# A change to a kernel

A Trainium2 kernel in raw Bass. Each change is traced through the code before it is run; then its result is given, and at the end why.

## The inputs

From the reference program:

~~~python
kernel_name = 'mk_macaron_d1_jaxref_r4_9c28f5'
_drawn_inputs = setup_inputs
def setup_inputs(seed: int=0):
    np.random.seed(seed)
    _w = jnp.asarray
    def _L0_attn_setup():
        import jax, jax.numpy as jnp
        import numpy as np
        E = 256
        HID = 256
        H = 16
        D = HID // H
        ROPE_BASE = 10000.0
        def _rope(t):
            S = t.shape[2]
            inv_freq = 1.0 / ROPE_BASE ** (jnp.arange(0, D, 2, dtype=jnp.float32) / D)
            ang = jnp.arange(S, dtype=jnp.float32)[:, None] * inv_freq[None, :]
            cos, sin = (jnp.cos(ang), jnp.sin(ang))
            t1, t2 = (t[..., 0::2], t[..., 1::2])
            r1 = t1 * cos - t2 * sin
            r2 = t1 * sin + t2 * cos
            return jnp.stack([r1, r2], axis=-1).reshape(t.shape).astype(t.dtype)
        key = jax.random.key(seed)
        ks = jax.random.split(key, 7)
        sc_in = 1.0 / np.sqrt(E)
        sc_hid = 1.0 / np.sqrt(HID)
        return {'x': jax.random.normal(ks[0], (2, 512, E), dtype=jnp.float32), 'Wq': jax.random.normal(ks[1], (HID, E), dtype=jnp.float32) * sc_in, 'Wk': jax.random.normal(ks[2], (HID, E), dtype=jnp.float32) * sc_in, 'Wv': jax.random.normal(ks[3], (HID, E), dtype=jnp.float32) * sc_in, 'bv': jax.random.normal(ks[4], (HID,), dtype=jnp.float32) * sc_in, 'Wo': jax.random.normal(ks[5], (E, HID), dtype=jnp.float32) * sc_hid, 'bo': jax.random.normal(ks[6], (E,), dtype=jnp.float32) * sc_hid}
    _L0_attn_in = _L0_attn_setup()
    def _L0_ffn_setup():
        import jax, jax.numpy as jnp
        import numpy as np
        import math
        BETA = 0.9
        THRESHOLD = 1.0
        NUM_STEPS = 5
        ALPHA = 2.0
        @jax.custom_vjp
        def spike_fn(u):
            return (u > 0).astype(u.dtype)
        def _spike_fwd(u):
            return (spike_fn(u), u)
        def _spike_bwd(u, g):
            s = jnp.pi / 2.0 * ALPHA * u
            return (g * (ALPHA / 2.0) / (1.0 + s * s),)
        spike_fn.defvjp(_spike_fwd, _spike_bwd)
        key = jax.random.key(seed)
        k1, k2, k3 = jax.random.split(key, 3)
        n_embd = 256
        x = jax.random.normal(k1, (4, 512, n_embd), dtype=jnp.float32)
        W_fc = jax.random.normal(k2, (4 * n_embd, n_embd), dtype=jnp.float32) / math.sqrt(n_embd)
        W_proj = jax.random.normal(k3, (n_embd, 4 * n_embd), dtype=jnp.float32) / math.sqrt(4 * n_embd)
        return {'x': x, 'W_fc': W_fc, 'W_proj': W_proj}
    _L0_ffn_in = _L0_ffn_setup()
    _d = {'L0_attn_x': _L0_attn_in['x'], 'L0_attn_Wq': _L0_attn_in['Wq'], 'L0_attn_Wk': _L0_attn_in['Wk'], 'L0_attn_Wv': _L0_attn_in['Wv'], 'L0_attn_bv': _L0_attn_in['bv'], 'L0_attn_Wo': _L0_attn_in['Wo'], 'L0_attn_bo': _L0_attn_in['bo'], 'L0_ffn_W_fc': _L0_ffn_in['W_fc'], 'L0_ffn_W_proj': _L0_ffn_in['W_proj']}
    _x0 = _d['L0_attn_x']
    _d['L0_attn_x'] = jax.random.normal(jax.random.fold_in(jax.random.key(seed), 1), (2, 2048, 256), dtype=_x0.dtype)
    del _x0
    return _d
def setup_inputs(seed=0):
    import zlib
    import numpy as np
    out = dict(_drawn_inputs(seed))
    spreads = {}
    factors = {}
    for name, (base, spread) in spreads.items():
        noise = np.random.default_rng([zlib.crc32(name.encode()), seed]).standard_normal(out[name].shape)
        drawn = base * np.exp(spread * noise) if base else spread * noise
        out[name] = jnp.asarray(drawn.astype(out[name].dtype))
    for name, factor in factors.items():
        out[name] = (out[name] * factor).astype(out[name].dtype)
    return out
~~~

## The kernel

This version passes the check below. Parts that the changes do not touch are left out, as marked.

~~~python
import numpy as np
import concourse.bass as bass
from concourse import mybir
from contextlib import ExitStack
F32 = mybir.dt.float32
F32R = mybir.dt.float32r
BF16 = mybir.dt.bfloat16
ALU = mybir.AluOpType
ACT = mybir.ActivationFunctionType
AX = mybir.AxisListType
P = 128
E = 256
EC = E // P
F = 1024
FC = F // P
B = 2
S = 2048
TOK = B * S
CH = 512
T = CH // P
NC = TOK // CH
H = 16
D = 16
G = 4
NG = H // G
EPS = 1e-5
BETA = 0.9
THRESHOLD = 1.0
STEPS = 5
HB = 4
LAG = 3
QS, KS = (0, 0, 1), (0, 1, 0)
NT = len(QS)
KR = NT * D
NEG = -3.0e38
def spikes_of(y):
    one, beta, y = np.float32(THRESHOLD), np.float32(BETA), np.float32(y)
    mem, n = np.float32(0.0), 0
    for _ in range(STEPS):
        mem = np.float32(np.float32(beta * mem) + y) - (one if mem > one else np.float32(0.0))
        n += int(mem > one)
    return n
def spike_levels():
    levels = []
    for k in range(1, STEPS + 1):
        low, high = (int(np.array(v, np.float32).view(np.int32)) for v in (0.0, 8.0 * THRESHOLD))
        while high - low > 1:
            mid = (low + high) // 2
            if spikes_of(np.array(mid, np.int32).view(np.float32)) >= k:
                high = mid
            else:
                low = mid
        levels.append(float(np.array(high, np.int32).view(np.float32)))
    return levels
LEVELS = spike_levels()
def ffn_phase(nc, first, src, dst, w, io, shared):
    tag = "a" if first else "c"
    with ExitStack() as ctx:
        def sb(name, shape, dt=F32):
            return ctx.enter_context(nc.sbuf_tensor(f"{name}_{tag}", shape, dt))
        def pb(name, shape, dt=F32):
            return ctx.enter_context(nc.psum_tensor(f"{name}_{tag}", shape, dt))
        def sem(name):
            return ctx.enter_context(nc.semaphore(f"{name}_{tag}"))
        PN = 3 * E if first else E
# ... lines 66 to 72 left out
        LN = 2 * T if first else T
# ... lines 74 to 104 left out
        else:
            names += ["a_in", "a_T", "a_hi", "a_evac", "o_done", "xb_done", "x2_done", "x2_out"]
        s = {n: sem(n) for n in names}
        passed_dve = sem("passed_dve")
        CONSTS = 16 * (1 if first else 2)
        def rows(ap, c):
            return ap[bass.ds(c * CH, CH), :].rearrange("(t p) e -> p t e", p=P)
        def wait(eng, name, value):
            if not isinstance(value, int) or value > 0:
                eng.wait_ge(s[name], value)
        def pipeline(body):
            for n in range(NC + (3 if first else 2)):
                body(n, lambda k: 0 <= n - k < NC)
        def columns(q):
            if not first:
                return 0, T
            return (0 if q <= NC - 1 else T), (2 * T if q >= 3 else T)
        def columns_before(q):
            return sum(hi - lo for lo, hi in map(columns, range(q)))
# ... lines 124 to 126 left out
            def load_weight(i):
                name, st, _, _ = split[i]
                sp.dma_start(st.rearrange("p (c n) -> p c n", n=w[name].shape[1]),
                             w[name].rearrange("(c p) n -> p c n", p=P)).then_inc(s["w_in_" + name], 16)
# ... lines 131 to 144 left out
            def load_x(c):
                wait(sp, "pre_norm" if first else "xb_done", c)
                sp.dma_start(xin[:, :, :], rows(src, c)).then_inc(s["x_in"], 16)
            def load_attn(c):
                wait(sp, "a_T", c)
                sp.dma_start(ain[:, :, :], rows(io["attn"], c)).then_inc(s["a_in"], 16)
            def load_rest(c):
                wait(sp, "sum_done", c)
                if not first:
                    wait(sp, "x2_out", 16 * (c + 1))
                sp.dma_start(xres[:, :, :], rows(src if first else io["x2"], c)).then_inc(s["res_in"], 16)
            def store_sum(c):
                wait(sp, "sum_done", c + 1)
                sp.dma_start(rows(dst, c), xsum[:, :, :]).then_inc(s["sum_out"], 16)
            def store_x2(c):
                wait(sp, "x2_done", c + 1)
                sp.dma_start(rows(io["x2"], c), x2[:, :, :]).then_inc(s["x2_out"], 16)
            def store_v(c):
                wait(sp, "v_evac", c + 1)
                sp.dma_start(rows(io["v"], c), v[:, :, :]).then_inc(s["v_out"], 16)
            def store_parts(c, x):
                wait(sp, "part_lo", 2 * c + x + 1)
                for a, tile in enumerate((qk_hi, qk_lo)):
                    for ab in range(2):
                        out = io["qkT"][a, x].rearrange("(h ab i) t -> ab h i t", h=H, ab=2)
                        sp.dma_start(out[ab, :, :, c * CH:(c + 1) * CH], tile[:, x, ab, :].bitcast(F32))\
                          .then_inc(s[f"qk_out{x}"], 16)
# ... lines 172 to 211 left out
            def std(q):
                lo, hi = columns(q)
                wait(act, "var", q + 1)
                act.activation(ln[:, 1, lo:hi], ln[:, 0, lo:hi], ACT.Sqrt).then_inc(s["std"], 1)
            def high(which, c, hi, bank=tps):
                wait(act, which + "_T", c + 1)
                if which == "mid":
                    wait(act, "proj_done", 3 * c)
                act.activation(hi[:, :, :], bank[:, :, :], ACT.Copy).then_inc(s[which + "_hi"], 1)
            def v_evac(c):
                wait(act, "proj_done", 3 * c + 3)
                wait(act, "v_out", 16 * c)
                act.activation(v[:, :, :], gps[:, :, :].rearrange("p g (t e) -> p (g t) e", e=E), ACT.Copy)\
                    .then_inc(s["v_evac"], 1)
            def part_high(c, x):
                wait(act, "rot_done", 4 * c + 2 * x + 2)
                wait(act, f"qk_out{x}", 64 * c)
                act.activation(qk_hi[:, x, :, :], rot[:, x, :, :], ACT.Copy).then_inc(s["part_hi"], 1)
# ... lines 230 to 278 left out
            def norm_stats(x, c0):
                for t in range(T):
                    dve.bn_stats(stats[:, c0 + t, :], x[:, t, :]).then_inc(s["stats"], 1)
            def norm_var(q):
                lo, hi = columns(q)
                wait(dve, "stats", columns_before(q + 1))
                dve.sem_inc(passed_dve, 1)
                for t in range(lo, hi):
                    dve.bn_aggr(mv[:, t, :], stats[:, t, :]).then_inc(s["aggr"], 1)
                wait(dve, "aggr", columns_before(q + 1))
                dve.tensor_scalar(ln[:, 0, lo:hi], mv[:, lo:hi, 1], EPS, None, ALU.add).then_inc(s["var"], 1)
# ... lines 290 to 302 left out
            def norm(which, c, q, x, o, c0):
                wait(dve, "rstd", q + 1)
                wait(dve, which + "_T", c)
                for t in range(T):
                    last = dve.tensor_scalar(o[:, t, :], x[:, t, :], mv[:, c0 + t, 0:1], ln[:, 3, c0 + t:c0 + t + 1],
                                             ALU.subtract, ALU.mult)
                last.then_inc(s[which + "_norm"], 1)
            def low(which, c, hi, lo, bank=tps):
                wait(dve, which + "_hi", c + 1)
                dve.tensor_tensor(lo[:, :, :], bank[:, :, :], hi[:, :, :].bitcast(F32), ALU.subtract)\
                   .then_inc(s[which + "_evac"], 1)
            def spikes(c, k):
                if k == 0:
                    wait(dve, "y_evac", c + 1)
                    wait(dve, "sum_done", c)
                    dve.tensor_scalar(count[:, :], y[:, :], LEVELS[0], None, ALU.is_ge).then_inc(s["spike"], 1)
                else:
                    wait(dve, "spike", STEPS * c + k)
                    dve.scalar_tensor_tensor(out=count[:, :], in0=y[:, :], scalar=LEVELS[k], in1=count[:, :],
                                             op0=ALU.is_ge, op1=ALU.add).then_inc(s["spike"], 1)
            def sum_(c):
                wait(dve, "spike", STEPS * (c + 1))
                wait(dve, "res_in", 16 * (c + 1))
                wait(dve, "sum_out", 16 * c)
                dve.scalar_tensor_tensor(out=xsum[:, :, :].rearrange("p t e -> p (t e)"), in0=count[:, :],
                                         scalar=0.5 / STEPS, in1=xres[:, :, :].rearrange("p t e -> p (t e)"),
                                         op0=ALU.mult, op1=ALU.add).then_inc(s["sum_done"], 1)
            def attn_sum(c):
                wait(dve, "o_done", c + 1)
                wait(dve, "xb_done", c + 1)
                wait(dve, "x2_out", 16 * c)
                dve.tensor_tensor(x2[:, :, :].rearrange("p t e -> p (t e)"), gps[:, :, :].rearrange("p g n -> p (g n)"),
                                  xb[:, :, :].rearrange("p t e -> p (t e)"), ALU.add).then_inc(s["x2_done"], 1)
                wait(dve, "x2_done", c + 1)
            def turn_pair(c, x):
                wait(dve, "proj_done", 3 * c + x + 1)
                wait(dve, "rot_done", 4 * c + 2 * x)
                if c == 0 and x == 0:
                    wait(dve, "table_in", 16)
                    wait(dve, "w_lo", 3)
                t0 = c * CH % S
                for m in range(2):
                    dve.tensor_tensor(turned[:, m], gps[:, :, :], table[:, m:m + 2, t0:t0 + CH], ALU.mult)\
                       .then_inc(s["turn_done"], 1)
# ... lines 347 to 382 left out
                            if has(-1) or has(2):
                                norm_var(it + 1)
                        if f == 0 and has(3):
                            turn_pair(it - 3, 0)
                        if f == 2 and (has(-1) or has(2)):
                            norm_scale(it + 1)
                    elif has(-1):
                        if f == 2:
                            norm_stats(x2, 0)
                            norm_var(it + 1)
                        if f == 4:
                            norm_scale(it + 1)
                            norm("pre", it + 1, it + 1, x2, xn, 0)
            def split_low(i):
                _, st, hi, lo = split[i]
                dve.wait_ge(s["w_hi"], i + 1)
                dve.tensor_tensor(lo[:, :, :].rearrange("p c n -> p (c n)"), st,
                                  hi[:, :, :].rearrange("p c n -> p (c n)").bitcast(F32), ALU.subtract)\
                   .then_inc(s["w_lo"], 1)
            if first:
                wait(dve, "x_in", 16)
                norm_stats(xin, 0)
                norm_var(0)
                split_low(0)
                norm_scale(0)
                norm("pre", 0, 0, xin, xn, 0)
            else:
                split_low(0)
                low("a", 0, mT_hi, mT_lo, gps)
                attn_sum(0)
                norm_stats(x2, 0)
                norm_var(0)
                norm_scale(0)
                norm("pre", 0, 0, x2, xn, 0)
                low("a", 1, mT_hi, mT_lo, gps)
            low("pre", 0, xT_hi, xT_lo)
            if first:
                split_low(1)
                split_low(2)
            pipeline(body)
        @block.gpsimd
        def _(pool):
            def rotate(c, x):
                n = 4 * c + 2 * x
                wait(pool, "turn_done", n + 2)
                wait(pool, "part_hi", 2 * (c - 1) + x + 1)
                wait(pool, "part_lo", 2 * (c - 1) + x + 1)
                for m, op in enumerate((ALU.subtract, ALU.add)):
                    pool.tensor_tensor(rot[:, x, m, :], turned[:, m, 0, :], turned[:, m, 1, :], op)\
                        .then_inc(s["rot_done"], 1)
                wait(pool, "part_hi", 2 * c + x + 1)
                wait(pool, "rot_done", n + 2)
                wait(pool, f"qk_out{x}", 64 * c)
                pool.tensor_tensor(qk_lo[:, x, :, :], rot[:, x, :, :], qk_hi[:, x, :, :].bitcast(F32), ALU.subtract)\
                    .then_inc(s["part_lo"], 1)
            def add_bias(c):
                wait(pool, "x_in", 16 * (c + 1))
                wait(pool, "x2_done", c)
                pool.tensor_tensor(xb[:, :, :], xin[:, :, :], bias[:, :].unsqueeze(1).broadcast_to([P, T, E]), ALU.add)\
                    .then_inc(s["xb_done"], 1)
            wait(pool, "const_in", CONSTS)
            if first:
                wait(pool, "w_lo", 3)
                for c in range(NC):
                    for x in range(2):
                        rotate(c, x)
            else:
                for c in range(NC):
                    add_bias(c)
        @block.tensor
        def _(pe):
            def up(it, f):
                n = it * FC + f
                if f == 0:
                    wait(pe, "pre_evac", it + 1)
                wait(pe, "relu_done", n - 1)
                for i, (wt, x, c) in enumerate([(a, b, c) for c in range(EC) for a, b in
                                                ((up_hi, xT_hi), (up_hi, xT_lo), (up_lo, xT_hi))]):
                    last = pe.matmul(ups[:, f % 2, :], wt[:, c, f * P:(f + 1) * P], x[:, c, :],
                                     start=(i == 0), stop=(i == 3 * EC - 1))
                last.then_inc(s["up_done"], 1)
            def down(it, f):
                if f == 0:
                    wait(pe, "y_evac", it)
                    if first and isinstance(it, int) and it == 0:
                        wait(pe, "w_lo", 2)
                wait(pe, "lo_done", it * FC + f + 1)
                for t in range(T):
                    for i, (wt, h) in enumerate(((down_hi, h_hi), (down_lo, h_hi), (down_hi, h_lo))):
                        last = pe.matmul(yps[:, t, :], h[:, f % HB, t * P:(t + 1) * P], wt[:, f, :],
                                         start=(f == 0 and i == 0 and t % 2 == 0), stop=(f == FC - 1 and i == 2),
                                         skip_group_check=True)
                last.then_inc(s["down_done"], 1)
            def turn(x, done, bank=tps):
                for t in range(T):
                    for c in range(EC):
                        last = pe.transpose(bank[:, c, t * P:(t + 1) * P], x[:, t, c * P:(c + 1) * P], ident[:, :])
                last.then_inc(s[done], 1)
            def project(out, t, c0, c1):
                for i, (wt, x, c) in enumerate([(a, b, c) for c in range(EC) for a, b in
                                                ((proj_hi, mT_hi), (proj_hi, mT_lo), (proj_lo, mT_hi))]):
                    last = pe.matmul(out, x[:, c, t * P:(t + 1) * P], wt[:, c, c0:c1],
                                     start=(i == 0), stop=(i == 3 * EC - 1))
                return last
            def project_pair(c, x):
                if x == 0:
                    wait(pe, "mid_evac", c + 1)
                    wait(pe, "v_evac", c)
                else:
                    wait(pe, "turn_done", 4 * c + 2)
                for ab in range(2):
                    n0 = (2 * x + ab) * P
                    for i, (wt, x_, k) in enumerate([(a, b, k) for k in range(EC) for a, b in
                                                     ((proj_hi, mT_hi), (proj_hi, mT_lo), (proj_lo, mT_hi))]):
                        last = pe.matmul(gps[:, ab, :], wt[:, k, n0:n0 + P], x_[:, k, :],
                                         start=(i == 0), stop=(i == 3 * EC - 1))
                last.then_inc(s["proj_done"], 1)
            def project_v(c):
                wait(pe, "turn_done", 4 * c + 4)
                for t in range(T):
                    last = project(gps[:, t // 2, (t % 2) * E:(t % 2 + 1) * E], t, 2 * E, 3 * E)
                last.then_inc(s["proj_done"], 1)
            def attn_turn(c):
                wait(pe, "a_in", 16 * (c + 1))
                wait(pe, "x2_done", c)
                turn(ain, "a_T", gps)
            def attn_out(c):
                wait(pe, "a_evac", c + 1)
                for t in range(T):
                    last = project(gps[:, t // 2, (t % 2) * E:(t % 2 + 1) * E], t, 0, E)
                last.then_inc(s["o_done"], 1)
            def body(it, has):
                for f in range(FC):
                    if f > 0 and has(0):
                        up(it, f)
                    if not first and f == 1 and has(-1):
                        attn_out(it + 1)
                    k = 0 if f >= LAG else 1
                    if has(k):
                        down(it - k, (f - LAG) % FC)
                    if first and f == 2 and has(3):
                        project_pair(it - 3, 1)
                    if first and f == 4 and has(3):
                        project_v(it - 3)
                    if first and f == 5 and has(2):
                        wait(pe, "mid_norm", it - 1)
                        turn(xm, "mid_T")
                    if first and f == 7 and has(2):
                        project_pair(it - 2, 0)
                    if f == 6 and has(-1):
                        if first and has(2):
                            wait(pe, "mid_evac", it - 1)
                        wait(pe, "pre_norm", it + 2)
                        turn(xn, "pre_T")
                    if f == 0 and has(0):
                        up(it, 0)
                    if not first and f == 5 and has(-2):
                        attn_turn(it + 2)
            wait(pe, "const_in", CONSTS)
            if not first:
                attn_turn(0)
                wait(pe, "w_lo", 1)
                attn_out(0)
                attn_turn(1)
            wait(pe, "pre_norm", 1)
            turn(xn, "pre_T")
            if first:
                wait(pe, "w_lo", 1)
            pipeline(body)
def attention_phase(nc, w, io):
    with ExitStack() as ctx:
        def sb(name, shape, dt=F32):
            return ctx.enter_context(nc.sbuf_tensor(name, shape, dt))
        def pb(name, shape, dt=F32):
            return ctx.enter_context(nc.psum_tensor(name, shape, dt))
        def sem(name):
            return ctx.enter_context(nc.semaphore(name))
        KB = S // P
        NJ = S // CH
        GROUPS = B * NG
        BLOCKS = NJ * (NJ + 1) * T // 2
        PBUF = 4
        MB = 3
        VW = 32
        HR = P // 2
        qT = [sb(f"qT{p}", [P, NJ, G // 2, CH], F32R) for p in range(2)]
        kT = [sb(f"kT{p}", [P, G // 2, S], F32R) for p in range(2)]
        v_in = [sb(f"v_in{p}", [P, KB, G * D]) for p in range(2)]
        v_w = [sb(f"v_w{p}", [P, KB, G, VW]) for p in range(2)]
        probs = sb("probs", [P, PBUF, G, CH])
        ident = sb("ident_b", [P, P])
        bias = sb("bias_b", [P, E])
        mask = sb("mask_b", [P, CH])
        masked = sb("masked", [P, MB, CH])
        maxes = sb("maxes", [P, 2, 2, G // 2, T, NJ])
        negmax = sb("negmax", [P, G * T])
        negparts = sb("negparts", [P, 2, G * T])
        shiftT = sb("shiftT", [2 * G * T, P])
        osum = sb("osum", [P, CH])
        denom = sb("denom", [P, T * G])
        att = sb("att", [P, T, G * D])
        s_ps = [pb(f"s_ps{p}", [P, 2, CH]) for p in range(2)]
        m_ps = pb("m_ps", [P, MB, CH])
        o_ps = pb("o_ps", [P, CH])
        const_in, mask_ok, bias_in, v_ones = (sem(n) for n in ("const_in_b", "mask_ok", "bias_in", "v_ones"))
        ones_ok = [sem(f"ones_ok{p}") for p in range(2)]
        qk_in = [sem(f"qk_in{p}") for p in range(2)]
        vs_in = [sem(f"vs_in{p}") for p in range(2)]
        v_ready, s_done, exp_done, diag_done, pv_done = (sem(n) for n in (
            "v_ready", "s_done", "exp_done", "diag_done", "pv_done"))
        max_done, max_read, neg_step, shift_in = (sem(n) for n in ("max_done", "max_read", "neg_step", "shift_in"))
        o_read, denom_done, att_out = (sem(n) for n in ("o_read", "denom_done", "att_out"))
        def block_no(n, j, b):
            return BLOCKS * n + 2 * j * (j + 1) + b
        def step_no(n, j):
            return NJ * n + j
        UNITS = [(j, t, hp, par, k, CH if k < j else P * (t + 1))
                 for j in range(NJ) for t in range(T) for hp in range(G // 2) for k in range(j + 1) for par in range(2)]
        MAX_FROM, MAX_TO, SUM = -20, 20, 3
        def place_units():
            cost = [u[5] + 110 for u in UNITS]
            room = []
            for s in range(MAX_FROM, MAX_TO):
                j, b = [(j, b) for j in range(NJ) for b in range(T * j + T)][s % BLOCKS]
                room.append(1 + T - max(0, b - T * j))
            slots, done, full, u = {}, 0, 0, 0
            for s, r in zip(range(MAX_FROM, MAX_TO), room):
                full += r * sum(cost) / sum(room)
                slots[s] = []
                while u < len(UNITS) and (done + cost[u] / 2 <= full):
                    slots[s].append(u)
                    done += cost[u]
                    u += 1
            assert u == len(UNITS)
            return slots
        def ring_order():
            unit_slots, order = place_units(), []
            for g in range(MAX_FROM, BLOCKS * GROUPS):
                for n in range(GROUPS):
                    order += [(g, ("unit", n, u)) for u in unit_slots.get(g - BLOCKS * n, [])]
                order += [(g, ("sums", n, j)) for n in range(GROUPS) for j in range(NJ) if block_no(n, j + 1, SUM) == g
                          or j == NJ - 1 and block_no(n + 1, 0, SUM) == g]
            order.append((BLOCKS * GROUPS, ("sums", GROUPS - 1, NJ - 1)))
            for n in range(GROUPS):
                for j in range(NJ):
                    last = max(i for i, (_, e) in enumerate(order) if e[0] == "unit" and e[1] == n and UNITS[e[2]][0] == j)
                    after = [i for i, (_, e) in enumerate(order) if i > last and e[0] == "unit"][:4]
                    at = after[-1] if after else last
                    order.insert(at + 1, (order[at][0], ("shift", n, j)))
            return order
        ORDER = ring_order()
        ITEM = {e: i for i, (_, e) in enumerate(ORDER)}
        ITEMS = {}
        for g, e in ORDER:
            ITEMS.setdefault(g, []).append(e)
        LAST_UNIT = {(e[1], UNITS[e[2]][0]): e for _, e in ORDER if e[0] == "unit"}
        TERMS = [(m, x, par) for m in range(NT) for x in range(2) for par in range(2)]
        LOADS, SHIFTS = 16 * NT * (2 + G) + 32, 16 * 4
        def wait(eng, sem, value):
            if value > 0:
                eng.wait_ge(sem, value)
        def place(n):
            return (n // NG) * S, n % NG
        def steps():
            return [(n, j) for n in range(GROUPS) for j in range(NJ)]
        block = ctx.enter_context(nc.Block())
        @block.sync
        def _(sp):
            def load(n, m, x, par):
                tok, group = place(n)
                p = n % 2
                rows = slice(HR * par + D * m, HR * par + D * (m + 1))
                heads = io["qkT"][(KS if x else QS)[m], x].rearrange("(g hp par d) t -> g par d hp t", g=NG, hp=G // 2, par=2)
                if x:
                    sp.dma_start(kT[p][rows, :, :].bitcast(F32), heads[group, par, :, :, tok:tok + S]).then_inc(qk_in[p], 16)
                else:
                    for hp in range(G // 2):
                        sp.dma_start(qT[p][rows, :, hp, :].bitcast(F32), heads[group, par, :, hp, tok:tok + S]
                                     .rearrange("d (j c) -> d j c", c=CH)).then_inc(qk_in[p], 16)
            def load_rest(n):
                tok, group = place(n)
                p = n % 2
                for par in range(2):
                    r0 = HR * par + KR
                    sp.dma_start(qT[p][r0:r0 + 2, :, :, :].bitcast(F32), qT[p][r0 + 2:r0 + 4, :, :, :].bitcast(F32))\
                      .then_inc(qk_in[p], 16)
                sp.dma_start(v_in[p][:, :, :], io["v"][tok:tok + S, group * G * D:(group + 1) * G * D]
                             .rearrange("(k p) n -> p k n", p=P)).then_inc(vs_in[p], 16)
            def shift(n, j):
                sp.wait_ge(max_read, ITEM["shift", n, j] + 1)
                for a in range(2):
                    for par in range(2):
                        row, c0 = HR * par + KR + a, G * T * a + G * T // 2 * par
                        out = qT[n % 2][row:row + 1, j, :, :].rearrange("o h (t q) -> o (h t) q", t=T)
                        sp.dma_start(out.bitcast(F32), shiftT[c0:c0 + G * T // 2, :]).then_inc(shift_in, 16)
            def store(n, j):
                tok, group = place(n)
                sp.wait_ge(max_read, ITEM["sums", n, j] + 1)
                sp.dma_start(io["attn"][tok + j * CH:tok + (j + 1) * CH, group * G * D:(group + 1) * G * D]
                             .rearrange("(t p) n -> p t n", p=P), att[:, :, :]).then_inc(att_out, 16)
            def moves(g):
                for what, n, j in ITEMS.get(g, []):
                    if what == "shift":
                        shift(n, j)
                    elif what == "sums":
                        store(n, j)
            sp.dma_start(ident[:, :], w["ident"]).then_inc(const_in, 16)
            sp.wait_ge(mask_ok, 1)
            sp.dma_start(mask[:, CH - P:CH], w["mask"]).then_inc(const_in, 16)
            sp.dma_start(bias[:, :], w["bv"].partition_broadcast(P)).then_inc(bias_in, 16)
            sp.wait_ge(ones_ok[0], 4)
            for term in TERMS:
                load(0, *term)
            load_rest(0)
            for g in range(MAX_FROM, 0):
                moves(g)
            sp.wait_ge(ones_ok[1], 4)
            for n in range(GROUPS):
                for x in range(BLOCKS):
                    if n + 1 < GROUPS:
                        if x == 0:
                            wait(sp, s_done, 2 * block_no(n, 0, 0))
                            wait(sp, v_ready, n)
                            load_rest(n + 1)
                        if x < len(TERMS):
                            load(n + 1, *TERMS[x])
                    moves(BLOCKS * n + x)
            moves(BLOCKS * GROUPS)
            sp.wait_ge(att_out, 16 * NJ * GROUPS)
        @block.gpsimd
        def _(pool):
            for par in range(2):
                pool.memset(qT[0][HR * par + HR // 2:HR * (par + 1), :, :, :].bitcast(F32), 0.0).then_inc(ones_ok[0], 1)
            for par in range(2):
                pool.memset(qT[1][HR * par + HR // 2:HR * (par + 1), :, :, :].bitcast(F32), 0.0).then_inc(ones_ok[1], 1)
            for par in range(2):
                pool.memset(kT[1][HR * par + HR // 2:HR * (par + 1), :, :].bitcast(F32), 1.0).then_inc(ones_ok[1], 1)
            pool.wait_ge(ones_ok[1], 4)
            for p in range(2):
                pool.memset(v_w[p][:, :, :, :], 0.0).then_inc(v_ones, 1)
                pool.wait_ge(v_ones, 2 * p + 1)
                pool.memset(v_w[p][:, :, :, D:D + 1], 1.0).then_inc(v_ones, 1)
                pool.wait_ge(v_ones, 2 * p + 2)
            def widen(n):
                _, group = place(n)
                pool.wait_ge(vs_in[n % 2], 16 * (n // 2 + 1))
                pool.tensor_tensor(v_w[n % 2][:, :, :, 0:D],
                                   v_in[n % 2][:, :, :].rearrange("p k (h d) -> p k h d", d=D),
                                   bias[:, group * G * D:(group + 1) * G * D].rearrange("p (h d) -> p h d", d=D).unsqueeze(1)
                                   .broadcast_to([P, KB, G, D]), ALU.add).then_inc(v_ready, 1)
            pool.wait_ge(bias_in, 16)
            widen(0)
            for n, j in steps():
                for a in range(T):
                    b = T * j + a
                    pool.wait_ge(exp_done, 2 * (block_no(n, j, b) + 1))
                    tile = probs[:, b % PBUF, :, P * a:P * (a + 1)]
                    pool.affine_select(out=tile, in_=tile, compare_op=ALU.is_ge, fill=0.0, base=0,
                                       pattern=[[0, G], [1, P]], channel_multiplier=-1).then_inc(diag_done, 1)
                if j == 1 and n + 1 < GROUPS:
                    widen(n + 1)
        @block.scalar
        def _(act):
            def read_sum(n, j):
                act.wait_ge(pv_done, block_no(n, j, T * j + T))
                if (n, j) != (0, 0):
                    act.wait_ge(max_done, ITEM["sums", (NJ * n + j - 1) // NJ, (j - 1) % NJ] + 1)
                act.activation(osum[:, :], o_ps[:, :], ACT.Copy).then_inc(o_read, 1)
            before = None
            for n, j in steps():
                for b in range(T * j + T):
                    off = max(0, b - T * j) * P
                    blk = block_no(n, j, b)
                    wait(act, pv_done, blk - PBUF + 1)
                    for hp in range(2):
                        act.wait_ge(s_done, 2 * blk + hp + 1)
                        act.activation(probs[:, b % PBUF, 2 * hp:2 * hp + 2, off:CH], s_ps[hp][:, :, off:CH], ACT.Exp,
                                       scale=D ** -0.5).then_inc(exp_done, 1)
                    if b == 1 and before:
                        read_sum(*before)
                before = (n, j)
            read_sum(*before)
        @block.vector
        def _(dve):
            def unit(e):
                j, t, hp, par, k, width = UNITS[e[2]]
                i = ITEM[e]
                dve.wait_ge(max_done, i + 1)
                out = maxes[:, j % 2, par, hp, t, k:k + 1]
                if k < j:
                    dve.tensor_reduce(out, m_ps[:, i % MB, 0:width], AX.X, ALU.max).then_inc(max_read, 1)
                else:
                    dve.tensor_tensor_reduce(masked[:, i % MB, 0:width], m_ps[:, i % MB, 0:width], mask[:, CH - width:CH], 1.0, NEG,
                                             ALU.add, ALU.max, out).then_inc(max_read, 1)
            def negate(n, j, k):
                t = step_no(n, j)
                if k == 0:
                    dve.wait_ge(max_read, ITEM[LAST_UNIT[n, j]] + 1)
                    dve.tensor_reduce(negmax[:, :], maxes[:, j % 2, :, :, :, 0:j + 1].rearrange("p a h t k -> p (a h t) k"), AX.X,
                                      ALU.max, negate=True).then_inc(neg_step, 1)
                elif k == 1:
                    dve.wait_ge(neg_step, 3 * t + 1)
                    if t:
                        dve.wait_ge(max_done, ITEM["shift", (t - 1) // NJ, (t - 1) % NJ] + 1)
                    dve.tensor_copy(negparts[:, 0, :].bitcast(F32R), negmax[:, :]).then_inc(neg_step, 1)
                else:
                    dve.wait_ge(neg_step, 3 * t + 2)
                    dve.tensor_tensor(negparts[:, 1, :].bitcast(F32R), negmax[:, :], negparts[:, 0, :], ALU.subtract)\
                       .then_inc(neg_step, 1)
            def shift_out(e):
                i = ITEM[e]
                dve.wait_ge(max_done, i + 1)
                wait(dve, shift_in, SHIFTS * step_no(e[1], e[2]))
                dve.tensor_copy(shiftT[:, :], m_ps[0:2 * G * T, i % MB, 0:P]).then_inc(max_read, 1)
            def normalise(e):
                t, i = step_no(e[1], e[2]), ITEM[e]
                dve.wait_ge(max_done, i + 1)
                if e[1] == GROUPS - 1 and e[2] == NJ - 1:
                    dve.wait_ge(max_read, i)
                sums = m_ps[:, i % MB, :].rearrange("p (g w) -> p g w", w=VW)
                dve.reciprocal(denom[:, :].unsqueeze(2), sums[:, :, D:D + 1]).then_inc(denom_done, 1)
                dve.wait_ge(denom_done, t + 1)
                wait(dve, att_out, 16 * t)
                dve.tensor_tensor(att[:, :, :].rearrange("p t (h d) -> p (t h) d", d=D), sums[:, :, 0:D],
                                  denom[:, :].unsqueeze(2).broadcast_to([P, T * G, D]), ALU.mult)\
                   .then_inc(max_read, 1)
            for par in range(2):
                dve.memset(kT[0][HR * par + HR // 2:HR * (par + 1), :, :].bitcast(F32), 1.0).then_inc(ones_ok[0], 1)
            dve.memset(mask[:, :], 0.0).then_inc(mask_ok, 1)
            dve.wait_ge(const_in, 32)
            pending = []
            for g in range(MAX_FROM, BLOCKS * GROUPS + 1):
                for e in ITEMS.get(g, []):
                    if e[0] == "unit":
                        unit(e)
                        if LAST_UNIT[e[1], UNITS[e[2]][0]] == e:
                            pending += [(e[1], UNITS[e[2]][0], k) for k in range(3)]
                    elif e[0] == "shift":
                        while pending:
                            negate(*pending.pop(0))
                        shift_out(e)
                    else:
                        normalise(e)
                    if pending:
                        negate(*pending.pop(0))
        @block.tensor
        def _(pe):
            def free_bank(i):
                wait(pe, max_read, i - MB + 1)
            def unit(e):
                n = e[1]
                j, t, hp, par, k, width = UNITS[e[2]]
                i = ITEM[e]
                if e[2] == 0:
                    pe.wait_ge(qk_in[n % 2], LOADS * (n // 2 + 1))
                free_bank(i)
                r0 = HR * par
                pe.matmul(m_ps[:, i % MB, 0:width], qT[n % 2][r0:r0 + HR, j, hp, t * P:(t + 1) * P],
                          kT[n % 2][r0:r0 + HR, hp, k * CH:k * CH + width], start=True, stop=True).then_inc(max_done, 1)
            def turn_shift(e):
                i = ITEM[e]
                free_bank(i)
                pe.wait_ge(neg_step, 3 * step_no(e[1], e[2]) + 3)
                pe.transpose(m_ps[0:2 * G * T, i % MB, 0:P], negparts[:, :, :].rearrange("p a c -> p (a c)"), ident[:, :])\
                  .then_inc(max_done, 1)
            def turn_sums(e):
                i = ITEM[e]
                free_bank(i)
                pe.wait_ge(o_read, step_no(e[1], e[2]) + 1)
                for t in range(T):
                    mm = pe.transpose(m_ps[:, i % MB, t * P:(t + 1) * P], osum[:, t * P:(t + 1) * P], ident[:, :])
                mm.then_inc(max_done, 1)
            def scores(n, j, b, hp):
                off = max(0, b - T * j) * P
                if b == 0 and hp == 0:
                    pe.wait_ge(shift_in, SHIFTS * (step_no(n, j) + 1))
                wait(pe, exp_done, 2 * block_no(n, j, b) + hp - 1)
                for par in range(2):
                    r0 = HR * par
                    mm = pe.matmul(s_ps[hp][:, par, off:CH], kT[n % 2][r0:r0 + HR, hp, b * P:(b + 1) * P],
                                   qT[n % 2][r0:r0 + HR, j, hp, off:CH], start=True, stop=True)
                mm.then_inc(s_done, 1)
            def products(n, j, b):
                off = max(0, b - T * j) * P
                blk = block_no(n, j, b)
                if b == 0:
                    wait(pe, o_read, step_no(n, j))
                    if j == 0:
                        pe.wait_ge(v_ready, n + 1)
                if b < T * j:
                    pe.wait_ge(exp_done, 2 * (blk + 1))
                else:
                    pe.wait_ge(diag_done, T * step_no(n, j) + b - T * j + 1)
                for h in range(G):
                    mm = pe.matmul(o_ps[VW * h:VW * (h + 1), off:CH], v_w[n % 2][:, b, h, :],
                                   probs[:, b % PBUF, h, off:CH], start=(b == 0), stop=(b == T * j + T - 1))
                mm.then_inc(pv_done, 1)
            def ring(items):
                for e in items:
                    if e[0] == "unit":
                        unit(e)
                    elif e[0] == "shift":
                        turn_shift(e)
                    else:
                        turn_sums(e)
            pe.wait_ge(const_in, 32)
            for g in range(MAX_FROM, 0):
                ring(ITEMS.get(g, []))
            slots = [(n, j, b) for n, j in steps() for b in range(T * j + T)]
            for g, (n, j, b) in enumerate(slots):
                items = ITEMS.get(g, [])
                units = sum(e[0] == "unit" for e in items)
                q = [units * quarter // 4 for quarter in range(4)]
                ring(items[:q[1]])
                scores(n, j, b, 0)
                ring(items[q[1]:q[2]])
                scores(n, j, b, 1)
                ring(items[q[2]:q[3]])
                if g >= 2:
                    products(*slots[g - 2])
                ring(items[q[3]:])
            for slot in slots[-2:]:
                products(*slot)
            ring(ITEMS[BLOCKS * GROUPS])
def build(nc, x, w, out):
    x1 = nc.dram_tensor("x1", (TOK, E), F32, kind="Internal").ap()
    v = nc.dram_tensor("v_tok", (TOK, E), F32, kind="Internal").ap()
    qkT = nc.dram_tensor("qkT_parts", (2, 2, E, TOK), F32, kind="Internal").ap()
    attn = nc.dram_tensor("attn_tok", (TOK, E), F32, kind="Internal").ap()
    x2 = nc.dram_tensor("x2_tok", (TOK, E), F32, kind="Internal").ap()
    with ExitStack() as ctx:
        shared = [ctx.enter_context(nc.sbuf_tensor(name, shape, F32R)) for name, shape in
                  (("up_hi", [P, EC, F]), ("up_lo", [P, EC, F]), ("down_hi", [P, FC, E]), ("down_lo", [P, FC, E]))]
        ffn_phase(nc, True, x, x1, w, {"v": v, "qkT": qkT}, shared)
        attention_phase(nc, w, {"v": v, "qkT": qkT, "attn": attn})
        ffn_phase(nc, False, x1, out, w, {"attn": attn, "x2": x2}, shared)
def kernel(L0_attn_x, L0_attn_Wq, L0_attn_Wk, L0_attn_Wv, L0_attn_bv, L0_attn_Wo, L0_attn_bo, L0_ffn_W_fc,
           L0_ffn_W_proj):
    import numpy as np
    import concourse.bacc as bacc
    from concourse.bass_utils import run_bass_kernel_spmd
    f32 = np.float32
    inv = (f32(1.0) / f32(10000.0) ** (np.arange(0, D, 2, dtype=f32) / f32(D))).astype(f32)
    angle = np.arange(S, dtype=f32)[:, None] * inv[None, :]
    def table(t):
        return np.tile(t.astype(f32).T, (H, 1))
    def halves(wt):
        m = np.asarray(wt).T.reshape(E, H, D // 2, 2)
        return [m[:, :, :, 0].reshape(E, -1), m[:, :, :, 1].reshape(E, -1)]
    arrays = {
        "x": np.asarray(L0_attn_x).reshape(TOK, E),
        "up": np.asarray(L0_ffn_W_fc).T,
        "down": np.asarray(L0_ffn_W_proj).T,
        "qkv": np.concatenate(halves(L0_attn_Wq) + halves(L0_attn_Wk) + [np.asarray(L0_attn_Wv).T], axis=1),
        "o": np.asarray(L0_attn_Wo).T,
        "bv": np.asarray(L0_attn_bv),
        "bo": np.asarray(L0_attn_bo),
        "rot": np.stack([table(np.cos(angle)), table(np.sin(angle)), table(np.cos(angle))], axis=1),
        "ident": np.eye(P, dtype=f32),
        "mask": np.triu(np.full((P, P), NEG, dtype=f32), k=1),
    }
    arrays = {k: np.ascontiguousarray(a) for k, a in arrays.items()}
    nc = bacc.Bacc("TRN2", target_bir_lowering=False, num_devices=1)
    w = {k: nc.dram_tensor(f"in_{k}", a.shape, F32, kind="ExternalInput").ap() for k, a in arrays.items()}
    out = nc.dram_tensor("out", (TOK, E), F32, kind="ExternalOutput").ap()
    build(nc, w["x"], w, out)
    r = run_bass_kernel_spmd(nc, [{f"in_{k}": a for k, a in arrays.items()}], core_ids=[0])
    return r.results[0]["out"].reshape(B, S, E)
~~~

## The check

Each version is built for the chip and then run in the instruction-level simulator with its race detector on. The run must end, and the outputs must be finite and agree with the reference within bounds. A version can fail by a data race, a semaphore race, a deadlock, NaN or inf, wrong values, a read of memory that it has not written, or a refusal by the build. The simulator fills memory that was never written with NaN and refuses most reads of bytes that still belong to an earlier tile.

## Change 1, to the kernel above

~~~diff
--- before.py
+++ after.py
@@ -580,7 +580,7 @@
         shiftT = sb("shiftT", [2 * G * T, P])
         osum = sb("osum", [P, CH])
         denom = sb("denom", [P, T * G])
-        att = sb("att", [P, T, G * D])
+        att = sb("att", [P, 2, T, G * D])
         s_ps = [pb(f"s_ps{p}", [P, 2, CH]) for p in range(2)]
         m_ps = pb("m_ps", [P, MB, CH])
         o_ps = pb("o_ps", [P, CH])
@@ -679,7 +679,7 @@
                 tok, group = place(n)
                 sp.wait_ge(max_read, ITEM["sums", n, j] + 1)
                 sp.dma_start(io["attn"][tok + j * CH:tok + (j + 1) * CH, group * G * D:(group + 1) * G * D]
-                             .rearrange("(t p) n -> p t n", p=P), att[:, :, :]).then_inc(att_out, 16)
+                             .rearrange("(t p) n -> p t n", p=P), att[:, j % 2, :, :]).then_inc(att_out, 16)
             def moves(g):
                 for what, n, j in ITEMS.get(g, []):
                     if what == "shift":
@@ -802,8 +802,8 @@
                 sums = m_ps[:, i % MB, :].rearrange("p (g w) -> p g w", w=VW)
                 dve.reciprocal(denom[:, :].unsqueeze(2), sums[:, :, D:D + 1]).then_inc(denom_done, 1)
                 dve.wait_ge(denom_done, t + 1)
-                wait(dve, att_out, 16 * t)
-                dve.tensor_tensor(att[:, :, :].rearrange("p t (h d) -> p (t h) d", d=D), sums[:, :, 0:D],
+                wait(dve, att_out, 16 * (t - 1))
+                dve.tensor_tensor(att[:, e[2] % 2, :, :].rearrange("p t (h d) -> p (t h) d", d=D), sums[:, :, 0:D],
                                   denom[:, :].unsqueeze(2).broadcast_to([P, T * G, D]), ALU.mult)\
                    .then_inc(max_read, 1)
             for par in range(2):
~~~

### Trace

1. Hunks in order.
- `att = sb("att", [P, 2, T, G * D])`: SBUF tile grows from 4·64·4 = 1024 to 2048 bytes per partition.
- `store`: the DMA source becomes `att[:, j % 2, :, :]`; semaphores `max_read` (wait) and `att_out` (+16).
- `normalise`: the wait becomes `att_out >= 16 * (t - 1)`; the output becomes `att[:, e[2] % 2, :, :]`.

2. Space. Per-partition bytes in the attention phase:
- shared: 4 × 8192 = 32768
- qT: 2 × 4·2·512·4 = 32768
- kT: 2 × 2·2048·4 = 32768
- v_in: 2 × 16·64·4 = 8192
- v_w: 2 × 16·4·32·4 = 16384
- probs: 4·4·512·4 = 32768
- ident 512, bias 1024, mask 2048, masked 6144
- maxes: 2·2·2·4·4·4 = 512
- small tiles and shiftT under 1 KiB, osum 2048, att 2048

The total is near 170 KiB, well under the roughly 208 KiB usable. Space closes.

3. Shapes. `att[:, j % 2, :, :]` is [P, T, 64], and the DRAM side is `"(t p) n -> p t n"`, [128, 4, 64]. They match. In `normalise`, the slice rearranged `"p t (h d) -> p (t h) d"` is [128, 16, 16]; t and h are contiguous within one half (strides 64 and 16), so they merge. `sums[:, :, 0:D]` is [128, 16, 16], and `denom` is broadcast to the same. One PSUM input plus one SBUF input is legal on VectorE.

4. Buffer index. With NJ = 4, t = 4n + j, so t % 2 = j % 2. At (0,3), t=3, half 1; at (1,0), t=4, half 0. Alternation holds across the group border. Both `store` and `normalise` use j, so they agree: `e[2]` is j in `("sums", n, j)`.

5. Write against earlier read of the same half. Step t overwrites the half stored by step t-2. The new wait needs 16(t-1), meaning stores 0..t-2 complete if increments arrive in store order. For t=0 the value is -16 and t=1 gives 0; `wait` skips both through `if value > 0`. For t=2 the wait is 16. Can store 1 be in flight then, and contribute to the 16?

6. Trace t=2. `store(0,1)` waits only `max_read >= ITEM["sums",0,1] + 1`, which `normalise(0,1)` supplies. `normalise(0,1)` has no att_out wait, since its value is 0. So SP can issue store 1 while store 0 is still unfinished: nothing in `store` waits for store 0. In the original, `normalise(t)` waited 16·t before producing the data for store t, so at most one store was outstanding. Now two can be.

7. What the count then means. The Trainium skill's DMA page says that up to 16 engines finish independently, and that two in-flight DMAs sharing one semaphore let early completions of the later one fill the count. It also says completion is not FIFO per issuing engine. Thus `att_out >= 16` at t=2 can be met by some of store 1's increments together with some of store 0's, with store 0 still reading half 0. The wait no longer identifies which store ended.

8. Does another path order store 0 before `normalise(0,2)`? DVE waits there are `max_done >= i+1` and `denom_done`; `max_done` comes from PE, whose waits are `max_read`, `o_read`, `neg_step`, `qk_in`, `shift_in`, `exp_done`, `v_ready`, `diag_done`. None derives from `att_out`. `shift_in` comes from SP DMAs on the same queue, but by the DMA page completion is not FIFO per issuing engine. `att_out` is otherwise awaited only at SP's end, `16 * NJ * GROUPS`. So no printed line orders store 0's completion before store 1's issue.

9. Is the ambiguity real to a checker, given how far apart the sums are? Store 0 is issued around slot block_no(0,1,3)=7 and store 1 around block_no(0,2,3)=15, which is long after 0 in time. Data would very likely be right in practice, but order by time is not order by semaphore. A wait for 16 when two unsynchronised DMAs each add 16 can be met by different increments.

10. Could the existing shared semaphores show such counting is tolerated? `shift_in` and `qk_in` receive many DMAs, but the next step's shift is issued only after DVE's `wait(dve, shift_in, SHIFTS * step_no(e[1], e[2]))` has asked for the total of everything issued so far. `LOADS * (n // 2 + 1)` likewise names a full batch. `att_out` after the change asks for a partial total, a different case.

11. Remaining places. The end wait, 16·4·8 = 512, is the full total. `max_read` increments from `normalise` are unchanged, as is the m_ps ring. No wait is unreachable: 16(t-1) is below the old 16t, so deadlock is ruled out.

12. Weighing. Values, space, shapes and progress hold. The fault is `wait(dve, att_out, 16 * (t - 1))` on one semaphore shared by two stores that may both be outstanding, first met at t=2. The consequence would also be a write to `att` half 0 against store 0's read, but the ambiguous wait comes first. The forecast is a semaphore race.

Verdict before the run: it fails with a semaphore race (chance of passing: 13 in 100).

### Result

The version failed with a semaphore race.

~~~text
SemaphoreRace: DVE (I-6754) waits for semaphore $167 att_out >= 32, which can be met by SP (I-3831) (incremented it to 32) and also by SP (I-3843) (incremented it to 48): on hardware the wait may pass after either.
~~~

## Trying a fix

Steps 6, 7 and 12 found this fault. The message shows it at t=3: `16 * (t - 1)` is 32, reached by one store's increment, while another takes `att_out` to 48 unordered. A repair needs one semaphore per half, each with at most one store outstanding.

~~~diff
--- before.py
+++ after.py
@@ -592,5 +592,6 @@
             "v_ready", "s_done", "exp_done", "diag_done", "pv_done"))
         max_done, max_read, neg_step, shift_in = (sem(n) for n in ("max_done", "max_read", "neg_step", "shift_in"))
-        o_read, denom_done, att_out = (sem(n) for n in ("o_read", "denom_done", "att_out"))
+        o_read, denom_done = (sem(n) for n in ("o_read", "denom_done"))
+        att_out = [sem(f"att_out{p}") for p in range(2)]
         def block_no(n, j, b):
             return BLOCKS * n + 2 * j * (j + 1) + b
@@ -680,5 +681,5 @@
                 sp.wait_ge(max_read, ITEM["sums", n, j] + 1)
                 sp.dma_start(io["attn"][tok + j * CH:tok + (j + 1) * CH, group * G * D:(group + 1) * G * D]
-                             .rearrange("(t p) n -> p t n", p=P), att[:, j % 2, :, :]).then_inc(att_out, 16)
+                             .rearrange("(t p) n -> p t n", p=P), att[:, j % 2, :, :]).then_inc(att_out[j % 2], 16)
             def moves(g):
                 for what, n, j in ITEMS.get(g, []):
@@ -709,5 +710,6 @@
                     moves(BLOCKS * n + x)
             moves(BLOCKS * GROUPS)
-            sp.wait_ge(att_out, 16 * NJ * GROUPS)
+            for p in range(2):
+                sp.wait_ge(att_out[p], 16 * NJ * GROUPS // 2)
         @block.gpsimd
         def _(pool):
@@ -803,5 +805,5 @@
                 dve.reciprocal(denom[:, :].unsqueeze(2), sums[:, :, D:D + 1]).then_inc(denom_done, 1)
                 dve.wait_ge(denom_done, t + 1)
-                wait(dve, att_out, 16 * (t - 1))
+                wait(dve, att_out[t % 2], 16 * (t // 2))
                 dve.tensor_tensor(att[:, e[2] % 2, :, :].rearrange("p t (h d) -> p (t h) d", d=D), sums[:, :, 0:D],
                                   denom[:, :].unsqueeze(2).broadcast_to([P, T * G, D]), ALU.mult)\
~~~

Before step t, its half has had `t // 2` stores, so the wait asks for all of them. The next store on that semaphore needs the `max_read` increment from the same `normalise`, after the wait. Each half ends at 16 * 16 = 256, which the final waits demand. `NJ` is even, so `t % 2` equals `j % 2`. One more semaphore is needed; the remaining risk is a hidden dependence on the old single-store ordering, which looks small. Chance of passing: 93 in 100.

The patched version passed the check.

The run confirms that the semaphore race is gone and that no other fault was hidden behind it; the patched version was not run on a chip. The patch cures the fault and gives up no overlap: both halves and two outstanding stores stay, for one more semaphore. "A repair needs one semaphore per half" is too strict: ordering each store after the previous one would also serve, at the cost of that overlap.

## Why change 1 failed

The rule: an increment that a wait does not count, and that could meet it in place of a counted one, must be ordered after the wait or after the counted increments. The Trainium skill's DMA page supports it, since two DMAs in flight on one semaphore can fill each other's count. Before the change `16 * t` left one store outstanding. By that page a chip could overwrite half 1 while store 1 reads it; slot spacing makes that unlikely in time (not run).

The trace in hindsight. The trace's forecast was right. Step 6 decided it (two stores may be outstanding), with step 7 applying the skill page's rule on shared semaphores.

Step 12 says "first met at t=2"; the reported wait is t = 3. The run therefore does not show the case at t = 2 that steps 7 and 12 describe. The two waits differ in the printed code: the loads of group 1 in slots 8 to 11 follow store 0 on SP's queue, and PE waits for all of them through `qk_in[1]` before the sums that `normalise(0, 2)` reads, while PE waits for the loads that follow store 1 only after the wait at t = 3. That may be why the checker named the later wait, but the message does not say.

Recounted and right: slots 7 and 15, LOADS as a full total, 512 at the end. Step 8's list of PE's waits leaves out `const_in`, which does not derive from `att_out` either, so its conclusion stands. The result settles the doubt of step 9: spacing in time did not count as order. The second consequence in step 12, overwriting half 0 under store 0, is ruled out in the patched version by the wait on that half's own semaphore.

To carry over. When one staging buffer fed to DMA stores becomes two and the reuse wait is relaxed by one transfer, check whether two stores can then be in flight on the same completion semaphore; a partial count does not tell which store ended, so give each half its own semaphore if the stores are to overlap.
